# Layer-normalised gated delta-rule attention followed by a ternary feed-forward block

A Trainium2 kernel in Tile, and a series of changes to it. Each change is traced through the code, then its result is given.

The input is 4 × 4096 × 512, so there are `NU` = 128 units of 32 tokens for four sequences at once, with `H` = 16 heads. A software-pipelined first phase walks `steps`: `AHEAD` stages build masked Gram blocks, `invert` solves groups of units by forward substitution on VectorE, and `BACK` stages apply the inverses, carry the state `S` and run the output projection and feed-forward part. In the steady state step number `k` serves chain unit `i = k - 19`, and `spans` says in which steps each group's inversion is traced. Tile dependencies order data between engines, while `in_order` fixes each engine's order to the traced one; tagged tiles such as `nat` and `q` rotate through `NP + 1` = 5 slots. A second phase recomputes only the units in which activation clipping matters.

## The inputs

The reference program's inputs, by name, type and shape:

~~~text
L0_attn_x: float32 [4, 4096, 512]
L0_attn_Wv: float32 [512, 512]
L0_attn_Wo: float32 [512, 512]
L0_attn_Wg: float32 [16, 512]
L0_attn_Wb: float32 [16, 512]
L0_ffn_weight: float32 [512, 512]
L0_ffn_ln_gamma: float32 [512]
L0_ffn_ln_beta: float32 [512]
~~~

## The kernel

This version passes the check below.

~~~python
from contextlib import ExitStack
import concourse.bass as bass
import concourse.tile as tile
from concourse import bass_isa, mybir
from concourse.masks import make_identity
from concourse._compat import with_exitstack
F32 = mybir.dt.float32
AF = mybir.ActivationFunctionType
ALU = mybir.AluOpType
AX = mybir.AxisListType
P = 128
LN_EPS_OUTER = 1e-5
LN_EPS_FFN = 1e-3
EPS = 1e-5
QB = 128.0
ROUND = 12582912.0
@with_exitstack
def kernel_body(
    ctx: ExitStack,
    tc: tile.TileContext,
    x: bass.AP,
    wv: bass.AP,
    wo: bass.AP,
    wg: bass.AP,
    wb: bass.AP,
    wf: bass.AP,
    ln_g: bass.AP,
    ln_b: bass.AP,
    out: bass.AP,
):
    nc = tc.nc
    B, T, D = x.shape
    H = wg.shape[0]
    DH = D // H
    KC = D // P
    NU = T // DH
    HQ = P // DH
    NQ = H // HQ
    assert D == 512 and DH == 32 and HQ == B == 4 and T % (4 * DH) == 0
    const = ctx.enter_context(tc.tile_pool(name="const", bufs=1))
    dram = ctx.enter_context(tc.tile_pool(name="dram", bufs=1, space=bass.MemoryType.DRAM))
    psum = ctx.enter_context(tc.tile_pool(name="psum", bufs=4, space=bass.MemoryType.PSUM))
    x1_d = dram.tile([NU, P, D], F32, name="x1_d")
    xn_d = dram.tile([NU, P, D], F32, name="xn_d")
    h_d = dram.tile([NU, P, D], F32, name="h_d")
    v_d = dram.tile([NU, P, D], F32, name="v_d")
    def bank(name):
        return psum.tile([P, 512], F32, tag="bank", name=name)
    def quad(name):
        return psum.tile([P, 4, 512], F32, tag="quad", name=name, bufs=1)
    ident = const.tile([P, P], F32, name="ident")
    make_identity(nc, ident)
    mhalf = const.tile([P, H], F32, name="mhalf")
    nc.gpsimd.memset(mhalf, -0.5)
    gmax = const.tile([P, NU], F32, name="gmax")
    negm = const.tile([P, NU], F32, name="negm")
    lng = const.tile([P, KC], F32, name="lng")
    lnb = const.tile([P, KC], F32, name="lnb")
    wq = const.tile([P, KC, D], F32, name="wq")
    beta = const.tile([P, 1], F32, name="beta")
    eps2 = const.tile([P, 1], F32, name="eps2")
    def bcast(ap, shape, axis):
        return ap.unsqueeze(axis).to_broadcast(shape)
    def quarters(b):
        return slice(b * DH, (b + 1) * DH)
    def power(pool, t, name):
        r = pool.tile([P, 1], F32, tag="rstd", name=f"rstd_{name}")
        nc.gpsimd.tensor_tensor(r, t, mhalf[:, 0:1], ALU.pow)
        return r
    def rstd_of(pool, var, eps, name):
        t = pool.tile([P, 1], F32, tag="vpe", name=f"vpe_{name}")
        nc.gpsimd.tensor_scalar_add(t, var, eps)
        return power(pool, t, name)
    def mean_var(pool, src, name):
        st = pool.tile([P, 6], F32, tag="st", name=f"st_{name}")
        nc.vector.bn_stats(st, src)
        mv = pool.tile([P, 2], F32, tag="mv", name=f"mv_{name}")
        nc.vector.bn_aggr(mv, st)
        return mv
    with ExitStack() as ph1:
        once = ph1.enter_context(tc.tile_pool(name="once", bufs=1))
        mneg = once.tile([P, DH], F32, name="mneg")
        diag = once.tile([P, DH], F32, name="diag")
        nc.gpsimd.memset(mneg, -1.0)
        nc.gpsimd.memset(diag, 1.0)
        for b in range(B):
            s = quarters(b)
            nc.gpsimd.affine_select(
                out=mneg[s, :], in_=mneg[s, :], compare_op=ALU.is_gt, fill=0.0,
                base=0, pattern=[[1, DH]], channel_multiplier=-1,
            )
        S = once.tile([P, B, NQ, P], F32, name="state")
        NBD = 2
        tbds = []
        for i in range(NBD):
            tbds.append(once.tile([P, H, P], F32, name=f"tbd_{i}"))
        wvbT = once.tile([P, KC, D + 2 * H], F32, name="wvbT")
        woT = once.tile([P, KC, D], F32, name="woT")
        wk = ph1.enter_context(tc.tile_pool(name="wk", bufs=2))
        stat = ph1.enter_context(tc.tile_pool(name="stat", bufs=6))
        cx = [{} for _ in range(NU)]
        sizes = [4, 4, 6, 6]
        NP = 4
        sizes += [2 * NP] * ((NU - sum(sizes)) // (2 * NP))
        sizes += [NU - sum(sizes)] * (sum(sizes) < NU)
        firsts = [sum(sizes[:g]) for g in range(len(sizes))]
        assert sum(sizes) == NU
        pairs = {}
        by_seq = "p k (b t) -> p k b t"
        by_head = "p (h d) -> p h d"
        half = D // 2
        HH = H // 2
        def load(i):
            xt = wk.tile([P, D], F32, tag="x", name=f"x_{i}", bufs=4)
            cx[i]["x"] = xt
            for b in range(B):
                nc.sync.dma_start(out=xt[quarters(b), :], in_=x[b, i * DH : (i + 1) * DH, :])
        def x_stats(i):
            cx[i]["mv"] = mean_var(stat, cx[i]["x"], f"a{i}")
        def x_norm(i):
            my = cx[i]
            mv = my.pop("mv")
            rs = rstd_of(stat, mv[:, 1:2], LN_EPS_OUTER, f"a{i}")
            nc.gpsimd.tensor_scalar_mul(negm[:, i : i + 1], mv[:, 0:1], -1.0)
            nb = stat.tile([P, 1], F32, tag="nb", name=f"nb_a{i}")
            nc.gpsimd.tensor_tensor(nb, negm[:, i : i + 1], rs, ALU.mult)
            my["rs"], my["nb"] = rs, nb
        def keys(i):
            my = cx[i]
            my["h"] = wk.tile([P, D], F32, tag="h", name=f"h_{i}")
            nc.scalar.activation(my["h"], my.pop("x"), AF.Identity, bias=my["nb"], scale=my["rs"])
            nc.sync.dma_start(out=h_d[i], in_=my["h"])
        def keys_turn(i):
            my = cx[i]
            h = my["h"]
            ps = bank(f"ps_hT_{i}")
            for k in range(KC):
                nc.tensor.transpose(ps[:, k * P : (k + 1) * P], h[:, k * P : (k + 1) * P], ident)
            hT = wk.tile([P, KC, P], F32, tag="hT", name=f"hT_{i}", bufs=3)
            hN = wk.tile([P, KC, P], F32, tag="hN", name=f"hN_{i}", bufs=3)
            my["hT"], my["hN"] = hT, hN
            nc.scalar.copy(hT.rearrange("p k t -> p (k t)"), ps)
            nc.scalar.copy(
                hN.rearrange(by_seq, b=B)[:, :, :, : DH - 1],
                ps.rearrange("p (k b t) -> p k b t", k=KC, b=B)[:, :, :, 1:],
            )
            if i > 0:
                nc.gpsimd.tensor_copy(
                    cx[i - 1]["hN"].rearrange(by_seq, b=B)[:, :, :, DH - 1 :],
                    hT.rearrange(by_seq, b=B)[:, :, :, 0:1],
                )
            if i == NU - 1:
                nc.gpsimd.memset(hN.rearrange(by_seq, b=B)[:, :, :, DH - 1 :], 0.0)
        def key_squares(i):
            my = cx[i]
            my["sq"] = wk.tile([P, D], F32, tag="sq", name=f"sq_{i}", bufs=1)
            nc.scalar.activation(my["sq"], my.pop("h"), AF.Square)
        def key_sums(i):
            my = cx[i]
            my["ss"] = stat.tile([P, H], F32, tag="ss", name=f"ss_{i}")
            nc.vector.tensor_reduce(
                my["ss"], my.pop("sq").rearrange(by_head, h=H), AX.X, ALU.add
            )
        def key_norms(i):
            my = cx[i]
            ss = my.pop("ss")
            nc.gpsimd.tensor_scalar_max(ss, ss, 1e-24)
            rn = stat.tile([P, H], F32, tag="rn", name=f"rn_{i}")
            nc.gpsimd.tensor_tensor(rn, ss, mhalf, ALU.pow)
            nrm = stat.tile([P, H], F32, tag="nrm", name=f"nrm_{i}")
            nc.gpsimd.tensor_tensor(nrm, ss, rn, ALU.mult)
            my["rn"], my["nrm"] = rn, nrm
        def values(i):
            my = cx[i]
            if i == 0:
                ps = bank("ps_g0")
                for k in range(KC):
                    nc.tensor.matmul(
                        ps[:, :H], lhsT=my["hT"][:, k, :], rhs=wvbT[:, k, D + H :],
                        start=(k == 0), stop=(k == KC - 1),
                    )
                my["gate"] = once.tile([P, H], F32, name="g0")
                nc.scalar.activation(my["gate"], ps[:, :H], AF.Sigmoid)
            my["v"] = wk.tile([P, D], F32, tag="v", name=f"v_{i}")
            my["ps_v"] = ps = bank(f"ps_v1_{i}")
            for k in range(KC):
                nc.tensor.matmul(
                    ps[:, : half + 2 * H], lhsT=my["hN"][:, k, :], rhs=wvbT[:, k, half:],
                    start=(k == 0), stop=(k == KC - 1),
                )
            gb = stat.tile([P, 2, H], F32, tag="gb", name=f"gb_{i}")
            nc.scalar.activation(
                gb, ps[:, half : half + 2 * H].rearrange("p (a h) -> p a h", a=2), AF.Sigmoid
            )
            gr = stat.tile([P, H], F32, tag="gr", name=f"gr_{i}", bufs=22)
            first = my["gate"] if i == 0 else cx[i - 1]["gate"]
            nc.sync.dma_start(out=gr[1:, :], in_=gb[: P - 1, 1, :])
            nc.sync.dma_start(
                out=gr[::DH, :], in_=first[(0 if i == 0 else DH - 1) :: DH, :]
            )
            my["beta"], my["gate"], my["gr"] = gb[:, 0, :], gb[:, 1, :], gr
        def values_out(i, lo):
            my = cx[i]
            s = slice(lo, lo + half)
            hs = slice(lo // DH, lo // DH + HH)
            nc.vector.tensor_tensor(
                my["v"][:, s].rearrange(by_head, h=HH),
                my.pop("ps_v")[:, :half].rearrange(by_head, h=HH),
                bcast(my["nrm"][:, hs], [P, HH, DH], 2), ALU.mult,
            )
            if lo == 0:
                nc.sync.dma_start(out=v_d[i], in_=my.pop("v"))
        def values_rest(i):
            my = cx[i]
            my["ps_v"] = ps = bank(f"ps_v0_{i}")
            for k in range(KC):
                nc.tensor.matmul(
                    ps[:, :half], lhsT=my["hN"][:, k, :], rhs=wvbT[:, k, :half],
                    start=(k == 0), stop=(k == KC - 1),
                )
        def masks(i):
            return nc.vector if i < sizes[0] else nc.gpsimd
        def writes(i):
            my = cx[i]
            bet = stat.tile([P, H], F32, tag="bet", name=f"bet_{i}", bufs=22)
            nc.gpsimd.tensor_tensor(bet, my["beta"], my["rn"], ALU.mult)
            nc.gpsimd.tensor_tensor(bet, bet, my["rn"], ALU.mult)
            my["bet"] = bet
            mb = wk.tile([P, H, DH], F32, tag="mb", name=f"mb_{i}", bufs=1)
            masks(i).tensor_tensor(
                mb.rearrange("p (j q) t -> p j q t", j=HQ),
                bcast(bet.rearrange("p (q j) -> p j q", j=HQ), [P, HQ, NQ, DH], 3),
                mneg.unsqueeze(1).unsqueeze(1).to_broadcast([P, HQ, NQ, DH]), ALU.mult,
            )
            my["mb"] = mb
        def gates(i):
            gr = cx[i]["gr"]
            nc.gpsimd.tensor_tensor(gr, gr, cx[i]["rn"], ALU.mult)
        def grams(i):
            my = cx[i]
            hT = my["hT"]
            my["ps_g"] = ps = quad(f"ps_gram_{i}")
            for q in range(NQ):
                for j in range(HQ):
                    rows = quarters(j)
                    nc.tensor.matmul(
                        ps[:, j, q * P : (q + 1) * P], lhsT=hT[rows, q, :],
                        rhs=hT[rows, q, :], start=True, stop=True,
                    )
        def blocks(i):
            my = cx[i]
            if i % 2 == 0:
                pairs[i // 2] = wk.tile(
                    [P, 2, H, DH], F32, tag="nat", name=f"nat_{i}", bufs=NP + 1
                )
            nat = pairs[i // 2][:, i % 2]
            ps = my.pop("ps_g")
            for b in range(B):
                s = quarters(b)
                nc.scalar.copy(
                    nat[s].rearrange("p (j q) t -> p j q t", j=HQ),
                    ps[s].rearrange("p j (q t) -> p j q t", q=NQ)[:, :, :, s],
                )
            my["nat"] = nat
        def masked(i):
            nat = cx[i].pop("nat")
            masks(i).tensor_tensor(nat, nat, cx[i].pop("mb"), ALU.mult)
        def invert(g):
            np_ = sizes[g] // 2
            pair = firsts[g] // 2
            na = wk.tile([P, NP, DH, DH], F32, tag="na", name=f"na_{g}", bufs=1)[:, :np_]
            def into(a):
                nc.vector.transpose(na[:, a], pairs.pop(pair + a).rearrange("p u h t -> p t (u h)"))
            def product(s, prs):
                m = DH - 1 - s
                pr = wk.tile([P, NP * (DH // 2) ** 2], F32, tag="pr", name=f"pr_{g}_{s}", bufs=1)
                prs[s] = pr[:, : np_ * m * s].rearrange("p (a t n) -> p a t n", a=np_, n=s)
                nc.vector.tensor_tensor(
                    prs[s], bcast(na[:, :, s + 1 :, s], [P, np_, m, s], 3),
                    bcast(na[:, :, s, :s], [P, np_, m, s], 2), ALU.mult,
                )
            def add(s, prs):
                nc.vector.tensor_tensor(
                    na[:, :, s + 1 :, :s], na[:, :, s + 1 :, :s], prs.pop(s), ALU.add
                )
            def ones():
                nc.vector.tensor_copy(
                    na.rearrange("p a t s -> p a (t s)")[:, :, :: DH + 1],
                    bcast(diag, [P, np_, DH], 1),
                )
            def out(a):
                q = wk.tile([P, 2, H, DH], F32, tag="q", name=f"q_{g}_{a}", bufs=NP + 1)
                nc.vector.transpose(q.rearrange("p u h t -> p t (u h)"), na[:, a])
                for w in range(2):
                    cx[2 * (pair + a) + w]["q"] = q[:, w]
            START = 190
            prs = {}
            ops = [(2 * DH * DH, into, (a,)) for a in range(np_)]
            for s in range(1, DH - 1):
                size = START + np_ * s * (DH - 1 - s)
                ops += [(size, product, (s, prs)), (size, add, (s, prs))]
            ops += [(START, ones, ())] + [(2 * DH * DH, out, (a,)) for a in range(np_)]
            whole = sum(o[0] for o in ops)
            for size, f, args in ops:
                f(*args)
                yield size / whole
        inv = {"ops": None, "done": 0.0, "due": 0.0, "steps": 1}
        def inverses(share):
            inv["due"] += share / inv["steps"]
            while inv["ops"] is not None and inv["done"] < inv["due"] - 1e-9:
                d = next(inv["ops"], None)
                if d is None:
                    inv["ops"] = None
                else:
                    inv["done"] += d
        def fetch(i):
            my = cx[i]
            for t, src in (("h", h_d), ("v", v_d)):
                my[t] = wk.tile([P, D], F32, tag=f"{t}2", name=f"{t}2_{i}", bufs=3)
                nc.sync.dma_start(out=my[t], in_=src[i])
        def expand(i):
            q = cx[i].pop("q")
            for b in range(B):
                s = quarters(b)
                nc.scalar.copy(tbds[i % NBD][s, :, s], q[s])
        def apply(i):
            my = cx[i]
            tbd = tbds[i % NBD]
            psu = bank(f"ps_u_{i}")
            psw = bank(f"ps_w_{i}")
            for qq in range(NQ):
                for src, ps in ((my["v"], psu), (my["h"], psw)):
                    for j in range(HQ):
                        hd = qq * HQ + j
                        nc.tensor.matmul(
                            ps[quarters(j), qq * P : (qq + 1) * P],
                            lhsT=src[:, hd * DH : (hd + 1) * DH], rhs=tbd[:, j * NQ + qq, :],
                            start=True, stop=True,
                        )
            ut = wk.tile([P, NQ, P], F32, tag="ut", name=f"ut_{i}", bufs=1)
            nc.scalar.copy(ut.rearrange("p q t -> p (q t)"), psu)
            wt = wk.tile([P, NQ, P], F32, tag="wt", name=f"wt_{i}", bufs=1)
            nc.scalar.mul(wt.rearrange("p q t -> p (q t)"), psw, -1.0)
            my["ut"], my["wt"] = ut, wt
        def errors(i):
            my = cx[i]
            ut, wt = my.pop("ut"), my.pop("wt")
            ps = bank(f"ps_f_{i}")
            for q in range(NQ):
                nc.tensor.matmul(
                    ps[:, q * P : (q + 1) * P], lhsT=ut[:, q, :], rhs=ident, is_transpose=True,
                    start=(q == 0), stop=False, skip_group_check=True,
                )
            for q in range(NQ):
                for b in range(B):
                    s = quarters(b)
                    nc.tensor.matmul(
                        ps[s, q * P : (q + 1) * P], lhsT=wt[:, q, s], rhs=S[:, b, q, :],
                        start=False, stop=(q == NQ - 1), skip_group_check=True,
                    )
            if i < NU - 1:
                my["e"] = wk.tile([P, D], F32, tag="e", name=f"e_{i}", bufs=1)
                nc.vector.tensor_tensor(
                    my["e"].rearrange(by_head, h=H), ps.rearrange(by_head, h=H),
                    bcast(my["bet"], [P, H, DH], 2), ALU.mult,
                )
            my["o"] = wk.tile([P, D], F32, tag="o", name=f"o_{i}")
            nc.vector.tensor_tensor(my["o"], my["v"], ps, ALU.subtract)
        def outputs(i):
            o3 = cx[i]["o"].rearrange(by_head, h=H)
            nc.gpsimd.tensor_tensor(o3, o3, bcast(cx[i]["gr"], [P, H, DH], 2), ALU.mult)
        def grow(i):
            my = cx[i]
            if i == NU - 1:
                return
            h, e = my["h"], my.pop("e")
            psd = quad(f"ps_ds_{i}")
            for q in range(NQ):
                for b in range(B):
                    s = quarters(b)
                    nc.tensor.matmul(
                        psd[:, b, q * P : (q + 1) * P], lhsT=h[s, q * P : (q + 1) * P],
                        rhs=e[s, q * P : (q + 1) * P], start=True, stop=True,
                    )
            for j in range(HQ):
                s = quarters(j)
                nc.vector.tensor_tensor(
                    S[s, :, :, s], psd[s].rearrange("p b (q d) -> p b q d", q=NQ)[:, :, :, s],
                    S[s, :, :, s], ALU.add,
                )
        def again(i):
            xr = wk.tile([P, D], F32, tag="xr", name=f"xr_{i}", bufs=3)
            cx[i]["xr"] = xr
            for b in range(B):
                nc.sync.dma_start(out=xr[quarters(b), :], in_=x[b, i * DH : (i + 1) * DH, :])
        def turned(i, src, name):
            ps = bank(f"ps_{name}_{i}")
            for k in range(KC):
                nc.tensor.transpose(ps[:, k * P : (k + 1) * P], src[:, k * P : (k + 1) * P], ident)
            return ps
        def squares(i, src, name, **kw):
            junk = wk.tile([P, D], F32, tag="junk", name=f"junk_{name}{i}", bufs=1)
            acc = stat.tile([P, 1], F32, tag="acc", name=f"acc_{name}{i}")
            nc.scalar.activation(junk, src, AF.Square, accum_out=acc, **kw)
            return acc
        def out_turn(i):
            my = cx[i]
            ps = turned(i, my.pop("o"), "oT")
            my["oT"] = wk.tile([P, KC, P], F32, tag="oT", name=f"oT_{i}", bufs=1)
            nc.scalar.copy(my["oT"].rearrange("p k t -> p (k t)"), ps)
        def project(i):
            my = cx[i]
            oT = my.pop("oT")
            my["ps_wo"] = ps = bank(f"ps_wo_{i}")
            for k in range(KC):
                nc.tensor.matmul(
                    ps, lhsT=oT[:, k, :], rhs=woT[:, k, :], start=(k == 0), stop=(k == KC - 1)
                )
            var = squares(i, ps, "b", scale=D**-0.5)
            my["rs_b"] = rstd_of(stat, var, LN_EPS_OUTER, f"b{i}")
        def residual(i):
            my = cx[i]
            x1 = wk.tile([P, D], F32, tag="x1", name=f"x1_{i}", bufs=6)
            nc.vector.scalar_tensor_tensor(
                x1, my.pop("ps_wo"), my.pop("rs_b"), my.pop("xr"), op0=ALU.mult, op1=ALU.add
            )
            nc.sync.dma_start(out=x1_d[i], in_=x1)
            my["x1"] = x1
        def x1_stats(i):
            my = cx[i]
            var = squares(i, my["x1"], "c", bias=negm[:, i : i + 1])
            t = stat.tile([P, 1], F32, tag="vpe", name=f"vpe_c{i}")
            nc.gpsimd.tensor_scalar(
                t, var, (1.0 + LN_EPS_FFN) / D, LN_EPS_OUTER * LN_EPS_FFN, ALU.mult, ALU.add
            )
            rs = power(stat, t, f"c{i}")
            nb = stat.tile([P, 1], F32, tag="nb", name=f"nb_c{i}")
            nc.gpsimd.tensor_tensor(nb, negm[:, i : i + 1], rs, ALU.mult)
            my["rs"], my["nb"] = rs, nb
        def x1_norm(i):
            my = cx[i]
            my["h3"] = wk.tile([P, D], F32, tag="h3", name=f"h3_{i}")
            nc.scalar.activation(
                my["h3"], my["x1"], AF.Identity, bias=my["nb"], scale=my["rs"]
            )
        def x1_turn(i):
            my = cx[i]
            ps = turned(i, my.pop("h3"), "xn")
            my["xn"] = xn = wk.tile([P, D], F32, tag="xn", name=f"xn_{i}", bufs=3)
            for k in range(KC):
                nc.scalar.activation(
                    xn[:, k * P : (k + 1) * P], ps[:, k * P : (k + 1) * P], AF.Identity,
                    bias=lnb[:, k : k + 1], scale=lng[:, k : k + 1],
                )
        def largest(i):
            xn = cx[i]["xn"]
            nc.vector.tensor_reduce(
                gmax[:, i : i + 1], xn, AX.X, ALU.max, apply_absolute_value=True
            )
            nc.sync.dma_start(out=xn_d[i], in_=xn)
        def ternary(i):
            my = cx[i]
            xn = my.pop("xn")
            my["ps_y"] = ps = bank(f"ps_y_{i}")
            for k in range(KC):
                nc.tensor.matmul(
                    ps, lhsT=xn[:, k * P : (k + 1) * P], rhs=wq[:, k, :],
                    start=(k == 0), stop=(k == KC - 1),
                )
            var = squares(i, ps, "y", scale=D**-0.5)
            t = stat.tile([P, 1], F32, tag="vpe", name=f"vpe_y{i}")
            nc.gpsimd.tensor_tensor(t, var, eps2, ALU.add)
            my["rs_y"] = power(stat, t, f"y{i}")
        def finish(i):
            my = cx[i]
            y = wk.tile([P, D], F32, tag="y", name=f"y_{i}")
            nc.vector.scalar_tensor_tensor(
                y, my.pop("ps_y"), my.pop("rs_y"), my.pop("x1"), op0=ALU.mult, op1=ALU.add
            )
            for b in range(B):
                nc.sync.dma_start(out=out[b, i * DH : (i + 1) * DH, :], in_=y[quarters(b), :])
        raws = {}
        def bring(name, w):
            r = raws[name] = [
                wk.tile([P, 2, H, DH], F32, tag="q", name=f"raw_{name}{n}", bufs=NP + 1)
                .rearrange("p u h t -> p u (h t)") for n in range(2)
            ]
            src = w.rearrange("(o p) i -> p o i", p=P)
            for n in range(2):
                nc.sync.dma_start(out=r[n], in_=src[:, 2 * n : 2 * n + 2, :])
        def bring_small(name, w):
            raws[name] = wk.tile([P, D], F32, tag="xr", name=f"raw_{name}", bufs=3)[:H]
            nc.sync.dma_start(out=raws[name], in_=w)
        def turn_weight(name, wt, sums=None):
            r = raws.pop(name)
            for k in range(KC):
                ps = bank(f"ps_{name}_{k}")
                for o in range(KC):
                    nc.tensor.transpose(
                        ps[:, o * P : (o + 1) * P], r[o // 2][:, o % 2, k * P : (k + 1) * P], ident
                    )
                if sums is None:
                    nc.scalar.copy(wt[:, k, 0:D], ps)
                else:
                    nc.scalar.activation(
                        wt[:, k, 0:D], ps, AF.Identity, accum_out=sums[:, k : k + 1]
                    )
        def turn_small(name, wt):
            r = raws.pop(name)
            ps = bank(f"ps_{name}")
            for k in range(KC):
                nc.tensor.transpose(
                    ps[:, k * H : (k + 1) * H], r[:, k * P : (k + 1) * P], ident[:H, :H]
                )
            nc.scalar.copy(wt, ps[:, : KC * H].rearrange("p (k h) -> p k h", k=KC))
        def centred(w, sums):
            nc.vector.tensor_scalar_mul(sums, sums, -1.0 / D)
            for k in range(KC):
                nc.scalar.activation(w[:, k, :], w[:, k, :], AF.Identity, bias=sums[:, k : k + 1])
        wm = once.tile([P, KC], F32, name="wm")
        part = once.tile([P, KC], F32, name="part")
        bsum = once.tile([P, 1], F32, name="bsum")
        rbeta = once.tile([P, 1], F32, name="rbeta")
        def ternary_scale():
            nc.vector.tensor_reduce(part, wq, AX.X, ALU.add, apply_absolute_value=True)
            nc.vector.tensor_reduce(bsum, part, AX.X, ALU.add)
            ones = wk.tile([P, D], F32, tag="junk", name="ones", bufs=1)
            nc.gpsimd.memset(ones[:, :P], 1.0 / (D * D))
            ps = bank("ps_beta")
            nc.tensor.matmul(ps[:, 0:1], lhsT=ones[:, :P], rhs=bsum, start=True, stop=True)
            nc.scalar.copy(beta, ps[:, 0:1])
        def ternary_round():
            nc.vector.tensor_scalar_add(rbeta, beta, EPS)
            nc.vector.reciprocal(rbeta, rbeta)
            nc.vector.tensor_scalar(wq, wq, rbeta, ROUND, ALU.mult, ALU.add)
            nc.vector.tensor_scalar(wq, wq, ROUND, 1.0, ALU.subtract, ALU.min)
        def ternary_centre():
            nc.vector.tensor_scalar_max(wq, wq, -1.0)
            nc.vector.tensor_reduce(part, wq, AX.X, ALU.add)
            centred(wq, part)
            nc.vector.tensor_tensor(eps2, beta, beta, ALU.mult)
            nc.vector.reciprocal(eps2, eps2)
            nc.vector.tensor_scalar_mul(eps2, eps2, LN_EPS_OUTER)
        BACK, AHEAD = "chain's unit", "unit of the blocks"
        plan = (
            (AHEAD, 5, load), (BACK, 2, fetch), (BACK, 0, again),
            (BACK, 0, errors), (AHEAD, -1, blocks), (BACK, -1, out_turn), (AHEAD, 2, keys),
            (AHEAD, 1, key_squares), (AHEAD, 0, values), (BACK, -2, x1_stats),
            (BACK, 0, outputs), (AHEAD, -1, masked), (AHEAD, 0, writes),
            (AHEAD, 0, values_out, half), (AHEAD, 1, key_sums), (BACK, 0, grow),
            (BACK, -5, finish),
            (AHEAD, 3, x_stats), (BACK, 2, expand), (BACK, -2, x1_norm), (BACK, -1, project),
            0.15, (BACK, -1, residual),
            (AHEAD, 2, keys_turn), (AHEAD, 1, key_norms), (AHEAD, 3, x_norm),
            (AHEAD, -1, gates), (AHEAD, 0, values_rest), (AHEAD, 0, values_out, 0),
            (BACK, -3, x1_turn), 0.35, (BACK, -3, largest), (BACK, -4, ternary),
            (BACK, 1, apply), (AHEAD, 0, grams), 0.5,
        )
        lead = (
            (AHEAD, 5, load), (AHEAD, 1, key_squares), (AHEAD, 2, keys), (AHEAD, 3, x_stats),
            (AHEAD, 3, x_norm), (AHEAD, 0, values), (AHEAD, 1, key_sums), (AHEAD, 1, key_norms),
            (AHEAD, -1, blocks), (AHEAD, 2, keys_turn), (AHEAD, -1, masked), 0.3,
            (AHEAD, 0, values_out, half), (AHEAD, 0, values_rest), (AHEAD, 0, writes), 0.35,
            (AHEAD, 0, values_out, 0), (AHEAD, -1, gates), (AHEAD, 0, grams), 0.35,
        )
        FAR = 4 * NP + 3
        START = sizes[0] + 6
        steps = [(None, k) for k in range(START)]
        def most(i):
            held = [f - p + 2 * NP + 4 for p, f in zip(firsts, firsts[1:]) if p - 2 >= i]
            return i + min(held + [FAR])
        k = START - 1
        for i in range(-2, NU + 6):
            k += 1
            assert k <= most(i)
            steps.append((i, k))
            if k < most(i + 1) - 1:
                k += 1
                steps.append((None, k))
        at_k = {k: n for n, (_, k) in enumerate(steps)}
        at_i = {i: n for n, (i, _) in enumerate(steps) if i is not None}
        ready = [at_k[f + n] for f, n in zip(firsts, sizes)]
        spans = []
        for g, f in enumerate(firsts):
            begin = max(ready[g], spans[-1][1] if g else 0)
            end = at_i[f - 2]
            assert begin < end
            spans.append((begin, end))
        traced = nc.cur_bb.bb.instructions
        last = {}
        nosync = mybir.DependencyInfo(mybir.DependencyClass.NoSync, mybir.DependencyReason.DATA)
        done = set()
        def do(f, *args):
            if (f, args) not in done and 0 <= args[0] < NU:
                done.add((f, args))
                f(*args)
        def in_order(seen):
            for ins in traced[seen:]:
                if ins.engine in last:
                    tc.add_manual_dep(ins, last[ins.engine], nosync, reason="in the order given")
                last[ins.engine] = ins.name
            return len(traced)
        seen = len(traced)
        do(load, 0), do(load, 1)
        bring("wv", wv)
        bring_small("wb", wb), bring_small("wg", wg)
        do(load, 2), do(load, 3)
        nc.sync.dma_start(out=wq, in_=wf.rearrange("(k p) u -> p k u", p=P))
        bring("wo", wo)
        with nc.allow_non_contiguous_dma(reason="two short vectors, once"):
            nc.sync.dma_start(out=lng, in_=ln_g.rearrange("(k p) -> p k", p=P))
            nc.sync.dma_start(out=lnb, in_=ln_b.rearrange("(k p) -> p k", p=P))
        nc.vector.memset(S, 0.0)
        for f in (x_stats, x_norm, keys, keys_turn, key_squares):
            do(f, 0)
        for f in (x_stats, x_norm, keys):
            do(f, 1)
        do(load, 4)
        do(key_sums, 0), do(key_norms, 0)
        turn_weight("wv", wvbT)
        do(keys_turn, 1), do(key_squares, 1)
        turn_small("wb", wvbT[:, :, D : D + H])
        turn_small("wg", wvbT[:, :, D + H :])
        do(x_stats, 2), do(x_norm, 2)
        for t_ in tbds:
            nc.vector.memset(t_, 0.0)
        between = {
            0: (ternary_scale,), 1: (lambda: turn_weight("wo", woT, wm), ternary_round),
            2: (lambda: centred(woT, wm), ternary_centre),
        }
        seen = in_order(seen)
        for n, (i, k) in enumerate(steps):
            for g, (begin, end) in enumerate(spans):
                if begin == n:
                    inv.update(ops=invert(g), done=0.0, due=0.0, steps=end - begin)
            for item in lead if i is None else plan:
                if isinstance(item, float):
                    inverses(item)
                    continue
                base = i if item[0] == BACK else k
                if base is not None:
                    do(item[2], base + item[1], *item[3:])
            if any(end == n + 1 for _, end in spans):
                inverses(1.0)
            for f in between.get(n, ()):
                f()
            seen = in_order(seen)
        for n in range(2):
            y = wk.tile([P, D], F32, tag="y", name=f"y_free{n}")
            nc.gpsimd.memset(y[:, 0:1], 0.0)
    with ExitStack() as ph2:
        once = ph2.enter_context(tc.tile_pool(name="once2", bufs=1))
        wk = ph2.enter_context(tc.tile_pool(name="wk2", bufs=1))
        TOP = QB - EPS
        gpart = once.tile([P, 1], F32, name="gpart")
        nc.vector.tensor_reduce(gpart, gmax, AX.X, ALU.max)
        gamma = once.tile([P, 1], F32, name="gamma")
        nc.gpsimd.partition_all_reduce(gamma, gpart, P, bass_isa.ReduceOp.max)
        qs = once.tile([P, 1], F32, name="qs")
        nc.vector.reciprocal(qs, gamma)
        nc.vector.tensor_scalar_mul(qs, qs, QB)
        ys = once.tile([P, 1], F32, name="ys")
        nc.vector.tensor_scalar(ys, gamma, beta, 1.0 / QB, ALU.mult, ALU.mult)
        ys2 = once.tile([P, 1], F32, name="ys2")
        nc.vector.tensor_tensor(ys2, ys, ys, ALU.mult)
        num = once.tile([P, NU], mybir.dt.int32, name="num")
        nc.gpsimd.iota(num, pattern=[[1, NU]], base=0, channel_multiplier=0)
        col = once.tile([P, NU], F32, name="col")
        nc.vector.tensor_copy(col, num)
        nc.gpsimd.iota(num[:, 0:1], pattern=[[1, 1]], base=0, channel_multiplier=1)
        row = once.tile([P, 1], F32, name="row")
        nc.vector.tensor_copy(row, num[:, 0:1])
        ahead = once.tile([P, NU], F32, name="ahead")
        nc.vector.tensor_scalar(ahead, col, row, None, ALU.is_gt)
        ps = bank("ps_gm")
        nc.tensor.transpose(ps[:, :P], gmax, ident)
        umax = once.tile([P, 1], F32, name="umax")
        nc.vector.tensor_reduce(umax, ps[:, :P], AX.X, ALU.max)
        again_ = once.tile([P, 1], F32, name="again")
        nc.vector.tensor_scalar(again_, umax, qs, TOP, ALU.mult, ALU.is_le)
        nc.vector.tensor_scalar(again_, again_, -1.0, 1.0, ALU.mult, ALU.add)
        ps = bank("ps_place")
        nc.tensor.matmul(ps[:, 0:1], lhsT=ahead, rhs=again_, start=True, stop=True)
        place = once.tile([P, 1], F32, name="place")
        nc.vector.tensor_copy(place, ps[:, 0:1])
        hit = once.tile([P, NU + 1], F32, name="hit")
        nc.vector.tensor_scalar(hit[:, :NU], col, place, again_, ALU.is_equal, ALU.mult)
        both = once.tile([P, 2], F32, name="both")
        nc.vector.tensor_copy(both[:, 0:1], row)
        nc.vector.memset(both[:, 1:2], 1.0)
        ps = bank("ps_list")
        nc.tensor.matmul(ps[0:1, :NU], lhsT=both[:, 0:1], rhs=hit[:, :NU], start=True, stop=True)
        nc.tensor.matmul(ps[0:1, NU : NU + 1], lhsT=both[:, 1:2], rhs=again_, start=True, stop=True)
        todo = once.tile([1, NU + 1], mybir.dt.int32, name="todo")
        nc.vector.tensor_copy(todo, ps[0:1, : NU + 1])
        count = nc.values_load(
            todo[0:1, NU : NU + 1], min_val=0, max_val=NU,
            skip_runtime_bounds_check_because="a count of units",
        )
        with tc.For_i(0, count, 1) as n:
            u = nc.values_load(
                todo[0:1, bass.ds(n, 1)], engines=[mybir.EngineType.SP], min_val=0,
                max_val=NU - 1, skip_runtime_bounds_check_because="the number of a unit",
            )
            xq = wk.tile([P, D], F32, tag="xq", name="xq")
            nc.sync.dma_start(out=xq, in_=xn_d[bass.ds(u, 1)].rearrange("o p d -> (o p) d"))
            x1 = wk.tile([P, D], F32, tag="x1", name="x1")
            nc.sync.dma_start(out=x1, in_=x1_d[bass.ds(u, 1)].rearrange("o p d -> (o p) d"))
            nc.vector.tensor_scalar(xq, xq, qs, TOP, ALU.mult, ALU.min)
            nc.vector.tensor_scalar_max(xq, xq, -TOP)
            ps = bank("ps_again")
            for k in range(KC):
                nc.tensor.matmul(
                    ps, lhsT=xq[:, k * P : (k + 1) * P], rhs=wq[:, k, :],
                    start=(k == 0), stop=(k == KC - 1),
                )
            y = wk.tile([P, D], F32, tag="y", name="y_again")
            var = wk.tile([P, 1], F32, tag="var", name="var")
            nc.scalar.activation(y, ps, AF.Square, scale=D**-0.5, accum_out=var)
            nc.gpsimd.tensor_scalar(var, var, ys2, LN_EPS_OUTER, ALU.mult, ALU.add)
            nc.gpsimd.tensor_tensor(var, var, mhalf[:, 0:1], ALU.pow)
            nc.gpsimd.tensor_tensor(var, var, ys, ALU.mult)
            nc.vector.scalar_tensor_tensor(y, ps, var, x1, op0=ALU.mult, op1=ALU.add)
            for b in range(B):
                nc.sync.dma_start(out=out[b, bass.ds(u * DH, DH), :], in_=y[quarters(b), :])
_INS = [
    "L0_attn_x", "L0_attn_Wv", "L0_attn_Wo", "L0_attn_Wg", "L0_attn_Wb",
    "L0_ffn_weight", "L0_ffn_ln_gamma", "L0_ffn_ln_beta",
]
def kernel(**inputs):
    import numpy as _np
    import concourse.bacc as _bacc
    import concourse.tile as _tile
    from concourse import mybir as _mybir
    from concourse.bass_utils import run_bass_kernel_spmd as _run
    nc = _bacc.Bacc("TRN2", target_bir_lowering=False, num_devices=1)
    arrays, args = {}, []
    for name in _INS:
        a = _np.ascontiguousarray(inputs[name])
        arrays[f"in_{name}_dram"] = a
        args.append(nc.dram_tensor(f"in_{name}_dram", a.shape, _mybir.dt.from_np(a.dtype), kind="ExternalInput").ap())
    shape = tuple(inputs["L0_attn_x"].shape)
    args.append(nc.dram_tensor("out_0_dram", shape, _mybir.dt.float32, kind="ExternalOutput").ap())
    with _tile.TileContext(nc, schedule_with_timeline_sim=True) as tc:
        kernel_body(tc, *args)
    r = _run(nc, [arrays], core_ids=[0])
    return r.results[0]["out_0_dram"]
~~~

## The check

Each version is built for the chip and then run in the instruction-level simulator with its race detector on. The run must end, and the outputs must be finite and agree with the reference within bounds. A version can fail by a data race (a PSUM bank conflict among them), a semaphore race, a deadlock, NaN or inf, wrong values, a read of memory that it has not written, or a refusal by the build. The simulator fills memory that was never written with NaN and refuses most reads of bytes that still belong to an earlier tile. Tile gives a tile its slot at its first write; tiles of one tag take their slots in the order in which the code first writes them, while other ready work may be reordered; a deadlock over slots is found when the kernel is built.

## Change 1, to the kernel above

~~~diff
--- before.py
+++ after.py
@@ -281,7 +281,7 @@
                 )
             def add(s, prs):
                 nc.vector.tensor_tensor(
-                    na[:, :, s + 1 :, :s], na[:, :, s + 1 :, :s], prs.pop(s), ALU.add
+                    na[:, :, :s, s + 1 :], na[:, :, :s, s + 1 :], prs.pop(s), ALU.add
                 )
             def ones():
                 nc.vector.tensor_copy(
~~~

In `invert`, `add` now reads and writes `na[:, :, :s, s + 1 :]` instead of `na[:, :, s + 1 :, :s]`, while `product` is untouched. Two things are to be checked: whether the operands of `add` agree in shape with the `prs.pop(s)` tile, and whether the sums land in the elements of `na` that later `product` calls and `out` read as the inverse.

At step `s` the view `na[:, :, :s, s + 1 :]` is `[P, np_, s, 31 - s]`, while `prs.pop(s)` is `[P, np_, 31 - s, s]`. For `s` = 1 that is 1 × 30 against 30 × 1. An operand reaches the engine as a start address with step and count pairs (the Trainium skill, "SBUF — State Buffer"), and both streams hold `np_*s*(31 - s)` elements per partition. They are added in stream order, so the counts agree although the axes do not.

`mneg` keeps only t > s, so `na[t, s]` starts strictly lower triangular. `product` reads `na[:, :, s + 1 :, s]` and `na[:, :, s, :s]`, all below the diagonal, but the sums now land above it. The lower triangle never gains its second-order terms. At `s` = 1, `na[2, 1]*na[1, 0]` goes into `na[0, 2]`.

`out` and `expand` copy the whole block, so `apply` gives token 0 terms from later tokens. In unit 0, where `S` is zero, `my["o"]` at token 0 must be v − v = 0; it is now nonzero, and `residual` rescales its projection by `rs_b`. The outputs are wrong from the first token.

Verdict: it gives wrong values.

Result: the version gave wrong values.

~~~text
output 0 (4, 4096, 512): relative error 2.671e-01 (under 2e-2 is asked for); farthest at (3, 0, 141): 4.127673625946045 for -1.0469744205474854
~~~

## Change 2, to the kernel above

~~~diff
--- before.py
+++ after.py
@@ -99,10 +99,9 @@
         wk = ph1.enter_context(tc.tile_pool(name="wk", bufs=2))
         stat = ph1.enter_context(tc.tile_pool(name="stat", bufs=6))
         cx = [{} for _ in range(NU)]
-        sizes = [4, 4, 6, 6]
+        sizes = [4, 6, 6]
         NP = 4
         sizes += [2 * NP] * ((NU - sum(sizes)) // (2 * NP))
-        sizes += [NU - sum(sizes)] * (sum(sizes) < NU)
         firsts = [sum(sizes[:g]) for g in range(len(sizes))]
         assert sum(sizes) == NU
         pairs = {}
@@ -584,6 +583,8 @@
         for g, f in enumerate(firsts):
             begin = max(ready[g], spans[-1][1] if g else 0)
             end = at_i[f - 2]
+            if g + 1 < len(sizes):
+                end = min(end, max(begin + 1, ready[g + 1]))
             assert begin < end
             spans.append((begin, end))
         traced = nc.cur_bb.bb.instructions
~~~

The change starts `sizes` at `[4, 6, 6]`, drops the line that appends a remainder, and caps each group's `end` at the next group's readiness. Two things are to be checked: whether `sizes` still sums to `NU`, and whether at each `out` the `q` tiles not yet read by `expand` leave a free slot among the `NP + 1` of that tag.

`sizes` begins with 4 + 6 + 6 = 16, and (128 − 16) // 8 appends fourteen 8s, 112 units. The total is 128 = `NU`, so the removed line has no remainder to add and `assert sum(sizes) == NU` holds.

The spans become (4, 10), (10, 16), (16, 24), then (f + 8, f + 16) for each 8-unit group starting at f, and (128, 137) for the last. No 8-unit group is squeezed below eight steps. The `out` calls are the last 12% of the weights, so in an eight-step span they fall in its last step, where `i` is f − 4 and `expand(f - 2)` already stands before the floats. The fourth tile takes the slot of units f − 4 and f − 3, already read.

The last group's `out` calls fall in steps 135 and 136, with `expand` traced through 118 and 119; its fourth tile needs 116 and 117. At the start, `turn_weight` has released the four raw tiles, groups 0 and 1 fill five slots, and group 2's tiles in step 23 need units 0–5, read by step 20. Every release is traced before its waiter.

Verdict: it passes the check.

Result: the version passed the check.

## Change 3, to the kernel above

~~~diff
--- before.py
+++ after.py
@@ -227,7 +227,7 @@
             nc.gpsimd.tensor_tensor(bet, bet, my["rn"], ALU.mult)
             my["bet"] = bet
             mb = wk.tile([P, H, DH], F32, tag="mb", name=f"mb_{i}", bufs=1)
-            masks(i).tensor_tensor(
+            nc.gpsimd.tensor_tensor(
                 mb.rearrange("p (j q) t -> p j q t", j=HQ),
                 bcast(bet.rearrange("p (q j) -> p j q", j=HQ), [P, HQ, NQ, DH], 3),
                 mneg.unsqueeze(1).unsqueeze(1).to_broadcast([P, HQ, NQ, DH]), ALU.mult,
~~~

In `writes`, the multiply that fills `mb` is now issued on `nc.gpsimd` for every unit, while `masked` still chooses its engine through `masks(i)`. Two things are to be checked: whether the single `mb` slot passes between the two engines without a circular wait in the traced order, and whether GpSimd may read `bet` and `mneg` through these broadcast views.

`mb` has `bufs=1`. `writes(k)` fills `mb_k` in step k, and `masked(k)` reads it in step k + 1. In both `lead` and `plan` the item `(AHEAD, -1, masked)` precedes `(AHEAD, 0, writes)`, so each step reads `mb_{k-1}` and then refills the slot. For units 0–3 the reader is VectorE and the writer now GpSimd, so `writes(1)` to `writes(4)` wait for VectorE's `masked(0)` to `masked(3)`.

Each such `masked(k - 1)` waits for `blocks(k - 1)`, traced earlier in the step, and for `mb_{k-1}` from the step before. `in_order` keeps each engine's order as traced. Every wait therefore points backwards in the trace, and no circle forms.

`bet` is filled on GpSimd and `mneg` by GpSimd's `memset` and `affine_select`; both, and `mb`, are SBUF tiles, so the ban on GpSimd operands in PSUM (the Trainium skill, "PSUM — Partial Sum Buffer") is not touched. The zero-step views are legal there: `masks(i)` already returned `nc.gpsimd` for this very multiply in units 4–127. Units 0–3 receive the same products.

Verdict: it passes the check.

Result: the version passed the check.

## Change 4, to the kernel above

~~~diff
--- before.py
+++ after.py
@@ -89,7 +89,52 @@
                 out=mneg[s, :], in_=mneg[s, :], compare_op=ALU.is_gt, fill=0.0,
                 base=0, pattern=[[1, DH]], channel_multiplier=-1,
             )
+        wvbT = once.tile([P, KC, D + 2 * H], F32, name="wvbT")
+        woT = once.tile([P, KC, D], F32, name="woT")
+        with tc.tile_pool(name="raw", bufs=2) as rawp:
+            for w, wt, n in ((wv, wvbT, "wv"), (wo, woT, "wo")):
+                raw = rawp.tile([P, KC, D], F32, tag="raw", name=f"raw_{n}")
+                nc.sync.dma_start(out=raw, in_=w.rearrange("(o p) i -> p o i", p=P))
+                for k in range(KC):
+                    ps = bank(f"ps_{n}_{k}")
+                    for o in range(KC):
+                        nc.tensor.transpose(
+                            ps[:, o * P : (o + 1) * P], raw[:, o, k * P : (k + 1) * P], ident
+                        )
+                    nc.scalar.copy(wt[:, k, 0:D], ps)
+            for w, wt, n in ((wb, wvbT[:, :, D : D + H], "wb"), (wg, wvbT[:, :, D + H :], "wg")):
+                raw = rawp.tile([H, D], F32, tag="raw_s", name=f"raw_{n}")
+                nc.sync.dma_start(out=raw, in_=w)
+                ps = bank(f"ps_{n}")
+                for k in range(KC):
+                    nc.tensor.transpose(
+                        ps[:, k * H : (k + 1) * H], raw[:, k * P : (k + 1) * P], ident[:H, :H]
+                    )
+                nc.scalar.copy(wt, ps[:, : KC * H].rearrange("p (k h) -> p k h", k=KC))
+        wm = once.tile([P, KC], F32, name="wm")
+        nc.vector.tensor_reduce(wm, woT, AX.X, ALU.add)
+        nc.vector.tensor_scalar_mul(wm, wm, -1.0 / D)
+        nc.vector.tensor_tensor(woT, woT, bcast(wm, [P, KC, D], 2), ALU.add)
+        part = once.tile([P, KC], F32, name="part")
+        nc.vector.tensor_reduce(part, wq, AX.X, ALU.add, apply_absolute_value=True)
+        nc.vector.tensor_reduce(beta, part, AX.X, ALU.add)
+        bsum = once.tile([P, 1], F32, name="bsum")
+        nc.gpsimd.partition_all_reduce(bsum, beta, P, bass_isa.ReduceOp.add)
+        nc.vector.tensor_scalar_mul(beta, bsum, 1.0 / (D * D))
+        rbeta = once.tile([P, 1], F32, name="rbeta")
+        nc.vector.tensor_scalar_add(rbeta, beta, EPS)
+        nc.vector.reciprocal(rbeta, rbeta)
+        nc.vector.tensor_scalar(wq, wq, rbeta, ROUND, ALU.mult, ALU.add)
+        nc.vector.tensor_scalar(wq, wq, ROUND, 1.0, ALU.subtract, ALU.min)
+        nc.vector.tensor_scalar_max(wq, wq, -1.0)
+        nc.vector.tensor_reduce(part, wq, AX.X, ALU.add)
+        nc.vector.tensor_scalar_mul(part, part, -1.0 / D)
+        nc.vector.tensor_tensor(wq, wq, bcast(part, [P, KC, D], 2), ALU.add)
+        nc.vector.tensor_tensor(eps2, beta, beta, ALU.mult)
+        nc.vector.reciprocal(eps2, eps2)
+        nc.vector.tensor_scalar_mul(eps2, eps2, LN_EPS_OUTER)
         S = once.tile([P, B, NQ, P], F32, name="state")
+        nc.vector.memset(S, 0.0)
         NBD = 2
         tbds = []
         for i in range(NBD):
~~~

The change inserts an early block that prepares `wvbT`, `woT`, `wq`, `beta` and `eps2` and clears `S`, while the later declarations and preparation code stay. Two things are to be checked: whether `wq` has been loaded from `wf` before the inserted `tensor_reduce` into `part` reads it, and whether the tiles declared a second time in `once` can obtain their memory.

`wq` is declared in `const`, and the only line that fills it from memory is `nc.sync.dma_start(out=wq, in_=wf.rearrange("(k p) u -> p k u", p=P))`, which stands after the `steps` and `spans` code. The inserted block stands right after the `affine_select` loop. Its `nc.vector.tensor_reduce(part, wq, AX.X, ALU.add, apply_absolute_value=True)` is the first instruction to touch `wq`. No earlier writer exists for it to wait on, and the load, traced later, is a write after that read and is ordered behind it. The simulator meets a read of `wq` bytes that nothing has written and refuses it.

The other place does not stop the build. `wvbT`, `woT`, `wm`, `part`, `bsum` and `rbeta` each share one slot of `once` under their repeated name. The first tiles' last accessors all lie in the inserted block, and later code uses the rebound names, so the slots pass on.

The later load and `ternary_` functions would rewrite `wq`, `beta` and `eps2`, but the early read has been refused by then.

Verdict: it reads memory that it has not written, or goes out of bounds.

Result: the version read memory that it had not written, or went out of bounds.

~~~text
RuntimeError: Attempt to read data for sbuf tensor wq_78 (id: 12) accessed memory that's uninitialized
~~~

## Change 5, to the kernel above

~~~diff
--- before.py
+++ after.py
@@ -56,7 +56,11 @@
     negm = const.tile([P, NU], F32, name="negm")
     lng = const.tile([P, KC], F32, name="lng")
     lnb = const.tile([P, KC], F32, name="lnb")
+    with nc.allow_non_contiguous_dma(reason="two short vectors, once"):
+        nc.sync.dma_start(out=lng, in_=ln_g.rearrange("(k p) -> p k", p=P))
+        nc.sync.dma_start(out=lnb, in_=ln_b.rearrange("(k p) -> p k", p=P))
     wq = const.tile([P, KC, D], F32, name="wq")
+    nc.sync.dma_start(out=wq, in_=wf.rearrange("(k p) u -> p k u", p=P))
     beta = const.tile([P, 1], F32, name="beta")
     eps2 = const.tile([P, 1], F32, name="eps2")
     def bcast(ap, shape, axis):
~~~

The change adds loads of `lng`, `lnb` and `wq` right after their tiles are declared, while the later loads of the same tiles remain. Two things are to be checked: whether both writes of each tile are ordered and carry the same data, and whether the second load of `wq` lands before `ternary_scale` reads it and `ternary_round` rewrites it.

The added lines load `lng` from `ln_g`, `lnb` from `ln_b` and `wq` from `wf`, through the same `rearrange` views as the later loads. No instruction writes those sources, so both loads of a tile carry identical bytes. A shared queue would not order the two: the completion semaphore does (the Trainium skill, "DMA: Bandwidth & Descriptors"). Both name the same tile in the traced code, so the second is a tracked write after write and gets a wait on the first. The two short vectors keep their `allow_non_contiguous_dma` block.

The second load of `wq` is traced before the loop over `steps`. `ternary_scale` is called from `between[0]`, after step 0, and its `tensor_reduce(part, wq, ...)` takes a read-after-write wait on the latest writer, the second load. `ternary_round`, from `between[1]`, rewrites `wq` later still, behind the same load. Nothing reads `wq` between the two loads, and no load follows the rounding.

`lng` and `lnb` are first read by `x1_turn(0)`, in the step with `i` = 3, also after both loads.

Verdict: it passes the check.

Result: the version passed the check.

## Change 6, on top of change 2

~~~diff
--- before.py
+++ after.py
@@ -583,8 +583,6 @@
         for g, f in enumerate(firsts):
             begin = max(ready[g], spans[-1][1] if g else 0)
             end = at_i[f - 2]
-            if g + 1 < len(sizes):
-                end = min(end, max(begin + 1, ready[g + 1]))
             assert begin < end
             spans.append((begin, end))
         traced = nc.cur_bb.bb.instructions
~~~

The change removes the cap on `end`, so each group's span again lasts until `at_i[f - 2]`, with `sizes` still starting at `[4, 6, 6]`. Two things are to be checked: whether `into` frees `nat` slots before `blocks` needs more than `NP + 1` pairs, and whether every group has `begin < end` and its `q` traced before `expand` reads it.

The spans are now (4, 10), (10, 18), (18, 26), (26, 33), (33, 41) and so on to (129, 137): an 8-unit group starting at f ≥ 24 begins at f + 9. `blocks(i)` is traced in step i + 1 and opens a `nat` pair at each even unit. In step f + 9, `blocks(f + 8)` opens the fifth pair beside the group's four. The four `into` calls weigh 12.1% and the step's share is 12.5%, so all fall in that step; the sixth pair opens in step f + 11. For f = 16, begin is 26, `blocks(25)` completes the fifth pair, a seven-step span gives 14.3%, and the sixth opens in step 27. Groups 0–2 have at most four pairs live. Five slots suffice.

Every span has `begin < end`. In step `end - 1` `inverses(1.0)` drains the group, and `expand(f)` stands in step `at_i[f - 2]`, which is `end`, so each `q` is traced before its reader. In step `end - 1` of an 8-unit group `i` is f − 3 and `expand` has reached f − 1, while the fourth `q` tile needs only units f − 4 and f − 3 released. Groups 0 and 1 fill the five slots, and group 2's tiles, in step 25, need units 0–5, read by step 20.

Verdict: it passes the check.

Result: the version passed the check.
